# A change to a kernel

A Trainium2 kernel in raw Bass. Each change is traced through the code before it is run; then its result is given, and at the end why.

## The inputs

The reference program's inputs, by name, type and shape:

~~~text
L0_attn_x: float32 [4, 1024, 512]
L0_attn_Wq: float32 [512, 512]
L0_attn_Wk: float32 [512, 512]
L0_attn_Wv: float32 [512, 512]
L0_attn_Wo: float32 [512, 512]
L0_attn_rms_w: float32 [512]
L0_ffn_W_syn: float32 [2048, 512]
L0_ffn_b_syn: float32 [2048]
L0_ffn_W_out: float32 [512, 2048]
L0_ffn_b_out: float32 [512]
L0_ffn_gamma: float32 [512]
L0_ffn_beta: float32 [512]
~~~

## The kernel

This version passes the check below. Parts that the changes do not touch are left out, as marked.

~~~python
from contextlib import ExitStack
import concourse.bass as bass
from concourse import mybir
F32 = mybir.dt.float32
F16 = mybir.dt.float16
BF16 = mybir.dt.bfloat16
I32 = mybir.dt.int32
ALU = mybir.AluOpType
ACT = mybir.ActivationFunctionType
AX = mybir.AxisListType
P = 128
E = 512
H, DH = 16, 32
HG = H // 4
N = 2048
KB = E // P
NB = N // P
TOPK = max(1, int(N * (1.0 - 0.9)))
NT = 32
CHUNKS = 8
RING = 5
XS = 256.0
# ... lines 23 to 25 left out
LN_EPS = 1e-5
RANKS = 32
AIM = 19.5
# ... lines 29 to 34 left out
def build(nc, x, Wq, Wk, Wv, Wo, rms_w, W_syn, b_syn, W_out, b_out, gamma, beta,
          t_rot, t_dmask, t_qdec, t_kdec, t_rc, t_keep, t_ident, t_iota, out):
    ctx = ExitStack()
    with ctx:
        def sb(name, shape, dt):
            return ctx.enter_context(nc.sbuf_tensor(name, shape, dt))[:]
# ... lines 41 to 52 left out
        rc = sb("rc", [P, CHUNKS, HG], F32)
# ... lines 54 to 81 left out
        hl = sb("hl", [P, 2, N], F16)
        xrn = sb("xrn", [P, RING, 2, E], F32)
        xr, xn = xrn[:, :, 0, :], xrn[:, :, 1, :]
# ... lines 85 to 87 left out
        aT = pair_a[:, 0:E].rearrange("p (g c) -> p g c", g=HG)
        sq = pair_a[:, E:2 * E].rearrange("p (g c) -> p g c", g=HG)
        weighed = [Pr[:, 0], Pr[:, 1], aT, sq]
        state = sb("state", [P, P], F32)
# ... lines 92 to 97 stand in the diff
        st6 = sb("st6", [P, 2, 6], F32)
        seed6 = sb("seed6", [P, 4, 6], F32)
        c = sb("c", [P, 64], F32)
        names = {}
        def col(name, n=1):
            k = names.setdefault(name, sum(m for m in widths.values()))
            widths.setdefault(name, n)
            return c[:, k:k + n]
        widths = {}
        mv, ve, r256, nm = col("mv", 2), col("ve"), col("r256"), col("nm")
        mvD, veD, rD = col("mvD", 2), col("veD"), col("rD")
# ... lines 109 to 117 stand in the diff
        tops = col("tops", 5)
        step_up, mant, att_factor, wo_back = col("step_up"), col("mant"), col("att_factor"), col("wo_back")
        failed = fail.bitcast(BF16)[:, 0:1]
        failint = sb("failint", [P, 1], I32)
        pc = sb("pc", [P, 64], F32)
        rmsw = sb("rmsw", [P, KB], F32)
        syn_thr, out_thr = (pc[:, 21:22], pc[:, 22:23]), (pc[:, 46:47], pc[:, 47:48])
        bs16 = cand[:, 1, 0:N // P]
# ... lines 126 to 140 left out
        p_ffn, p_wo = pb("p_ffn"), pb("p_wo")
# ... lines 142 to 148 left out
        S = {k: sem(k) for k in (
            *(f"{w}_loaded{q}" for w in ("syn", "out") for q in range(4)), *(f"qkv_loaded{m}" for m in range(3)),
            "synT0", "synT2", "syn_flip", "syn_flat1", "syn_flat3", "x_flip", *(f"outT{q}" for q in range(4)),
            "ident_loaded", "ident16_ready", "rot_loaded", "b_loaded", "bb_loaded", "rows_loaded", "tables_loaded", "dmask_loaded", "wo_loaded", "constants",
            "qkv_abs", "row_ready", "row_top", "row_all", "qkv_scale", "qkv_whi0", "qkv_whi1", "qkv_whi2", "qkv_wlo",
            "bsyn_max", "bout_ready", "syn_abs", "syn_absv", "syn_sum", "syn_thr", "syn_sign", "syn_tern",
# ... lines 155 to 169 left out
        def wait(eng, name, tile, per, n):
            value = tile.n * per + n
            if value <= 0:
                return
            eng.wait_ge(S[name], value)
        def apart(eng):
            eng.sem_inc(S["passed"], 1)
        def slot(ring, t):
            return ring[:, t.n % RING, :]
# ... lines 179 to 181 left out
        def net(d):
            return slot(xn, d) if d.n >= NT - 3 else y
# ... lines 184 to 187 left out
        T28, T29, T30, T31 = Tile(NT // 2 - 2, 0), Tile(NT // 2 - 2, 1), Tile(NT // 2 - 1, 0), Tile(NT // 2 - 1, 1)
# ... lines 189 to 312 left out
        def _(act):
            def sums(w, parts):
                for q in parts:
# ... lines 316 to 321 left out
                    nc.scalar.activation(signs_b, (out_in if w == "out" else syn_in)[q], ACT.Abs,
                                         accum_out=pc[:, n:n + 1]).then_inc(S[f"{w}_abs"], 1)
# ... lines 324 to 326 left out
            def qkv_sums(m):
# ... lines 328 to 330 left out
                nc.scalar.activation(signs_b, qkv_in[:, m].rearrange("p b d -> p (b d)"), ACT.Abs,
                                     accum_out=pc[:, 24 + m:25 + m]).then_inc(S["qkv_abs"], 1)
            def qkv_high(m):
                act.wait_ge(S["qkv_scale"], m + 1)
                nc.scalar.activation(wqkv[:, 0, :, m * E:(m + 1) * E], qkv_in[:, m], ACT.Copy,
                                     scale=pc[:, 36 + m:37 + m]).then_inc(S[f"qkv_whi{m}"], 1)
            def wo_rows():
                act.wait_ge(S["wo_scaled"], KB)
                act.wait_ge(S["syn_flip"], 4)
                nc.scalar.activation(signs_b, wo_in.rearrange("p b n -> p (b n)"), ACT.Abs,
                                     accum_out=pc[:, 57:58]).then_inc(S["wo_abs"], 1)
            def x_flat(a):
                for l in range(2):
                    act.wait_ge(S["x_flip"], 2 * a.n + l + 1)
                    nc.scalar.activation(xT[:, a.par, KB * l:KB * (l + 1), :].rearrange("p k t -> p (k t)"),
                                         x_flips[a.n][l], ACT.Copy).then_inc(S["xT_ready"], 8)
            def attention_high(u):
# ... lines 348 to 351 left out
                nc.scalar.activation(ahl[:, 0], aT, ACT.Copy).then_inc(S["ah_ready"], 1)
# ... lines 353 to 358 left out
            def out_mean():
                act.wait_ge(S["out_sum"], 1)
                nc.scalar.activation(pc[:, 8:12], rowsums["out"], ACT.Copy, scale=1.0 / (N * E),
                                     accum_out=scale_out).then_inc(S["out_mean"], 1)
            def qkv_out(b, m):
                wait(act, "qkv_done", b, 3, m + 1)
                if m == 0:
                    wait(act, "kv_done", b, 1, -1)
                    wait(act, "vd_ready", b, 1, -1)
# ... lines 368 to 373 stand in the diff
                if a.n == 4:
                    act.wait_ge(S["outT1"], 16)
                nc.scalar.activation(slot(xn, a), slot(xr, a), ACT.Identity, scale=r256,
                                     bias=nm).then_inc(S["xn_ready"], 1)
# ... lines 378 to 380 left out
                nc.scalar.activation(xhl[:, 0, :], slot(xr, a), ACT.Identity, scale=r256,
                                     bias=nm).then_inc(S["xh_ready"], 1)
            def qk_high(b):
                for m in range(2):
                    wait(act, "rot_step", b, 4, 4)
                    wait(act, "kST" if m else "qST", b, 16, 0)
                    nc.scalar.activation(qks[:, m, 0], qk[:, b.par, m * E:(m + 1) * E], ACT.Copy).then_inc(S["qk_hi"], 1)
            def syn_flat(q):
                for g in range(4):
                    act.wait_ge(S["syn_flip"], 2 * q - 2 + g + 1)
                    nc.scalar.activation(wsynT[:, 4 * q + g].rearrange("p k t -> p (k t)"), flips[q][g],
                                         ACT.Copy).then_inc(S["syn_flat3"], 1)
# ... lines 393 to 428 left out
            def first_count(t):
                wait(act, "guess_ready", t, 1, 1)
                wait(act, "z_out", t, 4, 4)
                wait(act, "av_done", t, 1, 0)
                nc.scalar.activation(unused, z[:, t.par, :], ACT.Sign, bias=nt0, accum_out=s1).then_inc(S["sum1"], 1)
            def second_count(t):
                wait(act, "nt_step", t, 5, 2)
                nc.scalar.activation(unused, z[:, t.par, :], ACT.Sign, bias=nt1, accum_out=s2).then_inc(S["sum2"], 1)
            def third_count(t):
                wait(act, "nt_step", t, 5, 5)
# ... lines 439 to 442 left out
                nc.scalar.activation(dst, z[:, t.par, :], ACT.Sign, bias=nt2, scale=BELOW,
                                     accum_out=s3).then_inc(S["sum3"], 1)
            def hidden_high(u, src):
# ... lines 446 to 449 left out
                nc.scalar.activation(hl[:, 0, :], src, ACT.Copy).then_inc(S["hi_ready"], 1)
            def out_normalised(d):
                wait(act, "yst", d, 4, 4)
                nc.scalar.activation(net(d), net(d), ACT.Identity, scale=rD, bias=mrD).then_inc(S["yn_ready"], 1)
            def attention_out(t):
                wait(act, "av_done", t, 1, 1)
                wait(act, "al_ready", t, 1, 0)
                nc.scalar.activation(aT, heads_out, ACT.Copy).then_inc(S["aT_ready"], 1)
                wait(act, "ss_done", t, 1, 0)
# ... lines 459 to 469 stand in the diff
                wait(act, "xT_ready", Tile(1, 0), 16, 16)
                sign("out", out_in[3][:, N // 2:N], halves_3[1], out_thr[1])
                sign("out", out_in[3], out_t[3], out_thr[0])
                attention_out(t)
                qk_high(Tile(0, 1))
                act.wait_ge(S["out_tern2"], 1)
                sign("out", out_in[0], signs_b, out_thr[1])
                act.wait_ge(S["outT2"], 16)
# ... lines 478 to 492 stand in the diff
                sign("out", out_in[1], out_t[1], out_thr[0])
                normalised(a)
                attention_out(t)
                qk_high(b)
            def step(act, i, p):
                a, b, t, u, d = (stage(i, p, k) for k in (2, 1, 0, -1, -2))
                if t.n == 0:
                    first_step()
                    return
# ... lines 502 to 524 stand in the diff
                wait(act, "ffn_done", T31, 1, 0)
# ... lines 526 to 545 stand in the diff
            last_steps()
        @block.gpsimd
        def _(pool):
            nc.gpsimd.memset(mhalf, -0.5).then_inc(S["constants"], 1)
            nc.gpsimd.memset(half, 0.5).then_inc(S["constants"], 1)
# ... lines 551 to 557 stand in the diff
                wait(pool, "xn_ready", a, 1, 1)
                wait(pool, "xh_ready", a, 1, 1)
                nc.gpsimd.tensor_tensor(xhl[:, 1, :], slot(xn, a), xhl[:, 0, :], ALU.subtract).then_inc(S["xl_ready"], 1)
            def biases(a):
                wait(pool, "xl_ready", a, 1, 1)
                nc.gpsimd.tensor_tensor(slot(xn, a), slot(xn, a), boutx, ALU.add).then_inc(S["xnb_ready"], 1)
                nc.gpsimd.tensor_tensor(slot(xr, a), slot(xr, a), bet, ALU.add).then_inc(S["beta_added"], 1)
            def rotary(b):
                wait(pool, "qkv_out", b, 3, 2)
                trig = rot[:, b.n % CHUNKS]
# ... lines 568 to 576 left out
            def rotary_added(b):
# ... lines 578 to 580 left out
                nc.gpsimd.tensor_tensor(q4[:, :, :, 0:8], q4[:, :, :, 0:8], r4, ALU.add).then_inc(S["rot_step"], 1)
            def qk_low(b):
                for m in range(2):
                    wait(pool, "qk_hi", b, 2, m + 1)
                    nc.gpsimd.tensor_tensor(qks[:, m, 1], qk[:, b.par, m * E:(m + 1) * E], qks[:, m, 0],
                                            ALU.subtract).then_inc(S["qk_lo"], 1)
            def q_joined(t):
                wait(pool, "qST", t, 16, 16)
                wait(pool, "inter_done", t, 1, -1)
                nc.gpsimd.tensor_tensor(qTd, qkT[:, 0, 0], qkT[:, 0, 1], ALU.add).then_inc(S["qT_joined"], 1)
# ... lines 591 to 597 stand in the diff
                pool.wait_ge(S["rot_loaded"], 16)
# ... lines 599 to 610 left out
                nc.gpsimd.tensor_tensor(pc[:, 55:56], pc[:, 52:53], half, ALU.pow).then_inc(S["spread_root"], 1)
# ... lines 612 to 614 left out
            def hidden_low(u, src):
                wait(pool, "hi_ready", u, 1, 1)
                wait(pool, "loT", u, 16, 0)
                nc.gpsimd.tensor_tensor(hl[:, 1, :], src, hl[:, 0, :], ALU.subtract).then_inc(S["lo_ready"], 1)
            def attention_low(u):
                wait(pool, "ah_ready", u, 1, 1)
                wait(pool, "w_out", u, 1, 2 if u.n < NT - 1 else 1)
                nc.gpsimd.tensor_tensor(ahl[:, 1], aT, ahl[:, 0], ALU.subtract).then_inc(S["al_ready"], 1)
            def out_root(d):
                wait(pool, "yst", d, 4, 3)
                nc.gpsimd.tensor_tensor(rD, veD, mhalf, ALU.pow).then_inc(S["rD_ready"], 1)
            def squares_added(t):
                wait(pool, "sq_ready", t, 1, 1)
                nc.gpsimd.tensor_tensor(sq[:, 0:2, :], sq[:, 0:2, :], sq[:, 2:4, :], ALU.add).then_inc(S["sq_sum"], 1)
                wait(pool, "sq_sum", t, 2, 1)
                nc.gpsimd.tensor_tensor(sq[:, 0, :], sq[:, 0, :], sq[:, 1, :], ALU.add).then_inc(S["sq_sum"], 1)
            def out_scaled(d):
                wait(pool, "yn_ready", d, 1, 1)
                nc.gpsimd.tensor_tensor(net(d), net(d), gam, ALU.mult).then_inc(S["yg_ready"], 1)
            def out_added(d):
# ... lines 635 to 638 left out
                nc.gpsimd.tensor_tensor(final(d), net(d), slot(xr, d), ALU.add).then_inc(S["out_ready"], 1)
            def out_threshold():
                pool.wait_ge(S["out_mean"], 1)
                nc.gpsimd.tensor_scalar(out_thr[0], scale_out, 1e-8, 0.5, ALU.add, ALU.mult).then_inc(S["out_thr"], 1)
                pool.wait_ge(S["out_thr"], 1)
                nc.gpsimd.tensor_scalar(out_thr[1], out_thr[0], -1.0, 1.0, ALU.mult, ALU.mult).then_inc(S["out_thr"], 1)
            def step(pool, i, p):
# ... lines 646 to 648 left out
                wait(pool, "qkv_out", t, 3, 3)
                wait(pool, "kv_done", t, 1, 0)
                if t.n == 0:
                    pool.wait_ge(S["tables_loaded"], 5 * 16)
# ... lines 653 to 669 stand in the diff
                if u:
                    hidden_low(u, z[:, u.par, :])
# ... lines 672 to 677 stand in the diff
                    rotary_added(b)
                    wait(pool, "fail_ready", t, 1, 1)
                if a:
                    low_half(a)
                if d:
                    out_root(d)
                if t.n == 0:
# ... lines 685 to 687 left out
                    nc.gpsimd.tensor_scalar(boutx, boutx, XS, 1.0, ALU.mult, ALU.mult).then_inc(S["bout_ready"], 1)
                    pool.wait_ge(S["bout_ready"], 1)
# ... lines 690 to 696 stand in the diff
                    squares_added(t)
                    if b.n < NT - 1:
                        rotary_added(b)
                if d and b.n < NT - 1:
# ... lines 701 to 703 left out
            def last_steps():
                root_of_squares(T30)
                wait(pool, "h_ready", T30, 1, 1)
                out_scaled(T28)
                out_added(T28)
# ... lines 709 to 719 stand in the diff
                out_scaled(T30)
                out_added(T30)
                out_root(T31)
# ... lines 723 to 726 left out
        def _(pe):
            after = {(1, 0): ("qkv_out", 2), (1, 1): ("qkv_out", 3), (0, 3): ("qkv_out", 6), (0, 4): ("qkv_out", 5),
                     (1, 3): ("z_out", 4), (1, 4): ("z_out", 3)}
            def row_flipped(k):
# ... lines 731 to 736 left out
                nc.tensor.transpose(p_ffn[0:1, at:at + P], pc[:, c0:c0 + 1], ident).then_inc(S["row_ready"], 1)
# ... lines 738 to 768 left out
            def projection(b, n, between=None):
# ... lines 770 to 793 left out
                bank = proj[(b.par + (n if n < 3 else 3 + turn(b, n - 3))) % 2]
                for m, (k, w) in enumerate(pairs):
# ... lines 796 to 799 left out
                    last = nc.tensor.matmul(bank, xT[:, b.par, k, :], w, start=m == 0, stop=m == len(pairs) - 1)
                last.then_inc(S["qkv_done" if n < 3 else "z_done"], 1)
# ... lines 802 to 808 stand in the diff
                row_spread(0)
# ... lines 810 to 1020 left out
        def _(dve):
            done = [0]
            def then(ins):
                done[0] += 1
                ins.then_inc(S["seed"], 1)
                dve.wait_ge(S["seed"], done[0])
# ... lines 1027 to 1037 left out
            def qkv_factor(m):
                dve.wait_ge(S["row_all"], m + 1)
                bound, pow_, scale = pc[:, 27 + m:28 + m], pc[:, 33 + m:34 + m], pc[:, 36 + m:37 + m]
# ... lines 1041 to 1079 left out
            def biases():
                dve.wait_ge(S["b_loaded"], 16)
                then(nc.vector.tensor_reduce(pc[:, 40:41], bs16, AX.X, ALU.max))
                then(nc.vector.tensor_reduce(pc[:, 42:43], bs16, AX.X, ALU.min))
                then(nc.vector.tensor_scalar(pc[:, 42:43], pc[:, 42:43], -1.0, None, ALU.mult))
                nc.vector.tensor_tensor(pc[:, 40:41], pc[:, 40:41], pc[:, 42:43], ALU.max).then_inc(S["bsyn_max"], 1)
# ... lines 1086 to 1092 left out
            def syn_weights():
# ... lines 1094 to 1100 left out
                then(nc.vector.reciprocal(pc[:, 44:45], pc[:, 43:44]))
                nc.vector.tensor_scalar(pc[:, 44:45], pc[:, 44:45], 16384.0, None, ALU.mult).then_inc(S["gb_scale"], 1)
                dve.wait_ge(S["gb_scale"], 1)
                then(nc.vector.scalar_tensor_tensor(gs, scale_syn, 0.5 / XS, pc[:, 44:45], ALU.mult, ALU.mult))
# ... lines 1105 to 1107 left out
                    nc.vector.tensor_copy(wsynT[:, 4 + g].rearrange("p k t -> p (k t)"),
                                          flips[1][g]).then_inc(S["syn_flat1"], 1)
# ... lines 1110 to 1119 stand in the diff
            def z_chunk(b, n):
                wait(dve, "z_done", b, 4, turn(b, n) + 1)
                if n == 0:
                    wait(dve, "lo_ready", b, 1, -1)
                nc.vector.scalar_tensor_tensor(z[:, b.par, n * 512:(n + 1) * 512], proj[(b.par + 3 + turn(b, n)) % 2], gs,
                                               gb[:, n * 512:(n + 1) * 512], ALU.mult, ALU.add).then_inc(S["z_out"], 1)
# ... lines 1126 to 1128 left out
            def prologue():
# ... lines 1130 to 1143 left out
                dve.wait_ge(S["tables_loaded"], 5 * 16)
                dve.wait_ge(S["gb_ready"], 1)
                for n in (0, 1, 3, 2):
                    z_chunk(first, n)
                    wait(dve, "z_out", first, 4, turn(first, n) + 1)
                    then(nc.vector.bn_stats(seed6[:, n, :], z[:, 0, n * 512:(n + 1) * 512]))
                    if n == 3:
                        row_topped(4)
                then(nc.vector.bn_aggr(pc[:, 50:52], seed6))
# ... lines 1153 to 1159 stand in the diff
                wo_factor()
            def wo_high():
                dve.wait_ge(S["wo_factor"], 1)
                nc.vector.tensor_scalar(wo[:, 0], wo_in, pc[:, 58:59], None, ALU.mult).then_inc(S["wo_high"], 1)
            def wo_low():
                dve.wait_ge(S["wo_high"], 1)
                dve.wait_ge(S["wo_factor"], 1)
                nc.vector.scalar_tensor_tensor(wo[:, 1], wo_in, pc[:, 58:59], wo[:, 0], ALU.mult,
                                               ALU.subtract).then_inc(S["wo_low"], 1)
            def ternary_of_signs(q, n):
                dve.wait_ge(S["out_sign"], n)
                if q < 3:
                    nc.vector.tensor_tensor(out_t[q], out_t[q], signs_b, ALU.add).then_inc(S[f"out_tern{q}"], 1)
                else:
                    for l in range(2):
                        part = out_t[q][:, l * N // 2:(l + 1) * N // 2]
                        nc.vector.tensor_tensor(part, part, halves_3[l], ALU.add).then_inc(S["out_tern3"], 1)
            def probs(t, i):
                wait(dve, "scores_done", t, 1, 1)
                if i < 2:
                    wait(dve, *(("sum2", t, 1, 1) if t.n == NT - 1 else ("sum3", t, 1, 1)))
# ... lines 1181 to 1200 left out
            def attention_normalised(u):
                wait(dve, "factors_spread", u, 1, 1)
                wait(dve, "aT_ready", u, 1, 1)
                spread = p_wo[:, P:2 * P].unsqueeze(1).to_broadcast([P, HG, P])
                nc.vector.scalar_tensor_tensor(aT, spread, AS, aT, ALU.mult, ALU.mult).then_inc(S["an_ready"], 1)
            def segments(t, k):
                wait(dve, "w_out", t, 1, 1)
                wait(dve, "top_step", t, 12, 0)
                for n in range(4 * k, 4 * k + 4):
                    nc.vector.max(cand[:, 0, 8 * n:8 * n + 8], masked[:, n * SEG:(n + 1) * SEG]).then_inc(S["seg_done"], 1)
            def flags(u, counted):
                wait(dve, "fail_all", u, 1, 1)
# ... lines 1213 to 1219 stand in the diff
                wait(dve, "ss_done", u, 1, 1)
                nc.vector.tensor_scalar(veR, sbank[0][:, 0:1], 1.0 / E, LN_EPS, ALU.mult, ALU.add).then_inc(S["veR_ready"], 1)
            def threshold(u):
                wait(dve, "fail_count", u, 1, 1)
                missed = dve.value_load(failint[0:1, 0:1])
                with dve.If(missed > 0):
                    wait(dve, "seg_done", u, 16, 16)
                    nc.vector.tensor_copy(masked, z[:, u.par, :]).then_inc(S["general"], 1)
                    with dve.Fori(0, TOPK // 8) as r:
# ... lines 1229 to 1238 left out
                    nc.vector.tensor_copy(val, fb8[:, TOPK % 8 - 1:TOPK % 8]).then_inc(S["general"], 1)
# ... lines 1240 to 1242 left out
                nc.vector.tensor_scalar(thr, val, 0.0, None, ALU.max).then_inc(S["thr_ready"], 1)
            def next_guess(u):
                nc.vector.tensor_scalar(vq, val, -0.25, None, ALU.mult).then_inc(S["guess_step"], 1)
                wait(dve, "guess_step", u, 1, 1)
                nc.vector.scalar_tensor_tensor(nt0, nt0, 0.75, vq, ALU.mult, ALU.add).then_inc(S["guess_ready"], 1)
            def hidden(u, dst):
# ... lines 1249 to 1266 stand in the diff
                if d.n < NT - 3:
# ... lines 1268 to 1287 stand in the diff
                wait(dve, "sum3", t, 1, 1)
                nc.vector.tensor_scalar(rank, s3, -0.5, TOPK - N / 2, ALU.mult, ALU.add).then_inc(S["top_step"], 1)
                wait(dve, "seg_done", t, 16, 16)
                nc.vector.tensor_reduce(m8, cand[:, 0, :].rearrange("p (s k) -> p s k", k=8)[:, :, 7], AX.X,
                                        ALU.max).then_inc(S["top_step"], 1)
                for r in range(RANKS // 8):
                    if r == 2 and between:
                        between()
                    nc.vector.max(top[:, 8 * r:8 * r + 8], cand[:, r % 2, :]).then_inc(S["top_step"], 1)
                    if r < RANKS // 8 - 1:
                        wait(dve, "top_step", t, 12, 3 + 2 * r)
                        nc.vector.match_replace(cand[:, (r + 1) % 2, :], top[:, 8 * r:8 * r + 8], cand[:, r % 2, :],
                                                -BIG).then_inc(S["top_step"], 1)
                        wait(dve, "top_step", t, 12, 4 + 2 * r)
                wait(dve, "top_step", t, 12, 9)
# ... lines 1303 to 1324 stand in the diff
                dve.wait_ge(S["dmask_loaded"], 16)
                probs(t, 0)
                probs(t, 1)
                z_chunk(b, 0)
# ... lines 1329 to 1332 left out
                z_chunk(b, 1)
                segments(t, 3)
                ternary_of_signs(3, 5)
                selection(t)
# ... lines 1337 to 1349 stand in the diff
                segments(t, 2)
# ... lines 1351 to 1354 left out
                z_chunk(b, 0)
                probs(t, 2)
                dve.wait_ge(S["out_mean"], 1)
                then(nc.vector.scalar_tensor_tensor(so, scale_out, 0.5 * XS / 16384.0, pc[:, 43:44], ALU.mult,
# ... lines 1359 to 1365 left out
            def step(dve, i, p):
# ... lines 1367 to 1370 left out
                z_chunk(t, 3)
# ... lines 1372 to 1377 left out
                hidden(u, z[:, u.par, :])
# ... lines 1379 to 1408 stand in the diff
                segments(t, 3)
                selection(t)
                z_chunk(b, 2)
# ... lines 1412 to 1415 left out
            def last_low(q):
                dve.wait_ge(S["hq_high"], q + 1)
                nc.vector.tensor_tensor(hT[:, NB + 4 * q:NB + 4 * q + 4, :].rearrange("p b t -> p (b t)"), h_flips[q],
                                        hT[:, 4 * q:4 * q + 4, :].rearrange("p b t -> p (b t)"),
                                        ALU.subtract).then_inc(S["hq_low"], 1)
            def last_steps():
                z_chunk(T31, 3)
                flags(T30, p_wo[0:1, 0:1])
                state_moved(T30)
                mean_square(T30)
                threshold(T30)
# ... lines 1427 to 1437 stand in the diff
                probs(T31, 1)
# ... lines 1439 to 1442 left out
                attention_added(T30)
                segments(T31, 2)
# ... lines 1445 to 1467 stand in the diff
                wait(dve, "xnb_ready", T31, 1, 1)
                for l in range(2):
                    part = last[:, l * E // 2:(l + 1) * E // 2]
                    wait(dve, "ffn_done", T31, 1, l + 1)
                    nc.vector.scalar_tensor_tensor(part, half_ffn[l], so, part, ALU.mult, ALU.add).then_inc(S["y_ready"], 1)
                    wait(dve, "y_ready", T31, 1, l + 1)
                    nc.vector.bn_stats(st6[:, l, :], part).then_inc(S["half_stat"], 1)
                dve.wait_ge(S["half_stat"], 2)
                nc.vector.bn_aggr(mvD, st6).then_inc(S["yst"], 2)
                wait(dve, "yst", T31, 4, 2)
                nc.vector.tensor_scalar(veD, mvD[:, 1:2], LN_EPS * XS * XS, None, ALU.add).then_inc(S["yst"], 1)
                wait(dve, "yst", T31, 4, 3)
                nc.vector.scalar_tensor_tensor(last, last, mvD[:, 0:1], gam, ALU.subtract, ALU.mult).then_inc(S["t_ready"], 1)
                dve.wait_ge(S["t_ready"], 1)
                wait(dve, "rD_ready", T31, 1, 1)
                wait(dve, "att_added", T31, 1, 1)
                nc.vector.scalar_tensor_tensor(last, last, rD, slot(xr, T31), ALU.mult, ALU.add).then_inc(S["out_ready"], 1)
# ... lines 1485 to 1489 left out
def tables():
# ... lines 1491 to 1506 left out
    rc = keep[:, :, None] * np.repeat(rg.T ** 128.0, DH, axis=0)[:, None, :]
# ... lines 1508 to 1533 left out
~~~

## The check

Each version is built for the chip and then run in the instruction-level simulator with its race detector on. The run must end, and the outputs must be finite and agree with the reference within bounds. A version can fail by a data race, a semaphore race, a deadlock, NaN or inf, wrong values, a read of memory that it has not written, or a refusal by the build. The simulator fills memory that was never written with NaN and refuses most reads of bytes that still belong to an earlier tile. The race detector takes semaphore waits and drains, with what follows from them, as order. Queue order serves between TensorE's matmuls and transposes, except in the row-tile case below; on another engine it does not order a compute instruction's write after an earlier compute instruction's read, whatever the distance. It also counts as data races, when nothing orders them, two engines on one PSUM bank and 32-partition quadrant, reads included; two matmuls from different row tiles of one tiling mode into one bank and quadrant; and two Pool instructions in which different Q7 cores both read or both write the same 16 partitions, the cores being counted from each operand's start partition. A wait on an engine's compute instruction covers its earlier compute instructions. Most reads of SBUF or PSUM bytes last written under another tensor's name are refused, padding included.

## Change 1, to the kernel above

~~~diff
--- before.py
+++ after.py
@@ -92,6 +92,7 @@
         kvs = sb("kvs", [P, P], F32)
         pair_b = sb("pair_b", [P, 2 * E], F32)
         y, o = pair_b[:, 0:E], pair_b[:, E:2 * E]
+        dump_x, dump_y = sb("dump_x", [P, E], BF16), sb("dump_y", [P, E], BF16)
         cand = sb("cand", [P, 2, SEGS * 8], F32)
         top = sb("top", [P, RANKS], F32)
         sel = sb("sel", [P, RANKS], F32)
@@ -109,9 +110,12 @@
         mrD = col("mrD")
         veR, rstdR = col("veR"), col("rstdR")
         mhalf, half = col("mhalf"), col("half")
+        xsum, xmean, xvar, eps_x = (col(k) for k in ("xsum", "xmean", "xvar", "eps_x"))
+        ysum, ymean, yvar, eps_y = (col(k) for k in ("ysum", "ymean", "yvar", "eps_y"))
+        none_left, crowded = col("none_left"), col("crowded")
         nt0, nt1, pre, nt2, t2 = (col(k) for k in ("nt0", "nt1", "pre", "nt2", "t2"))
         s1, s2, s3, rank, val, m8, fail, thr = (col(k) for k in ("s1", "s2", "s3", "rank", "val", "m8", "fail", "thr"))
-        ndh, off, vq = col("ndh"), col("off"), col("vq")
+        ndh, noff, vq = col("ndh"), col("noff"), col("vq")
         gs, so, ppp = col("gs"), col("so"), col("ppp")
         scale_syn, scale_out = col("scale_syn"), col("scale_out")
         fb8 = col("fb8", 8)
@@ -368,6 +372,52 @@
                 dst = qk[:, b.par, m * E:(m + 1) * E] if m < 2 else v[:, b.par, :]
                 nc.scalar.activation(dst, proj[(b.par + m) % 2], ACT.Copy,
                                      scale=QS / (WS * XS)).then_inc(S["qkv_out"], 1)
+            def row_stats(a):
+                act.wait_ge(S[f"x_loaded{a.par}"], a.half * 16 + 16)
+                nc.scalar.activation(dump_x, slot(xr, a), ACT.Copy, accum_out=xsum).then_inc(S["ln_stat"], 1)
+                wait(act, "ln_stat", a, 4, 1)
+                nc.scalar.activation(xmean, xsum, ACT.Copy, scale=-1.0 / E).then_inc(S["ln_stat"], 1)
+                wait(act, "ln_stat", a, 4, 2)
+                nc.scalar.activation(dump_x, slot(xr, a), ACT.Square, bias=xmean, accum_out=xvar).then_inc(S["ln_stat"], 1)
+                wait(act, "ln_stat", a, 4, 3)
+                nc.scalar.activation(ve, xvar, ACT.Identity, scale=1.0 / (E * XS * XS), bias=eps_x).then_inc(S["ln_stat"], 1)
+            def row_shift(a):
+                wait(act, "r256_ready", a, 1, 1)
+                nc.scalar.activation(nm, xmean, ACT.Copy, scale=r256).then_inc(S["nm_ready"], 1)
+            def out_stats(d):
+                wait(act, "y_ready", d, 1, 1)
+                nc.scalar.activation(ymean, ysum, ACT.Copy, scale=-1.0 / E).then_inc(S["yst"], 1)
+                wait(act, "yst", d, 4, 1)
+                nc.scalar.activation(dump_y, net(d), ACT.Square, bias=ymean, accum_out=yvar).then_inc(S["yst"], 1)
+                wait(act, "yst", d, 4, 2)
+                nc.scalar.activation(veD, yvar, ACT.Identity, scale=1.0 / E, bias=eps_y).then_inc(S["yst"], 1)
+            def out_shift(d):
+                wait(act, "rD_ready", d, 1, 1)
+                nc.scalar.activation(mrD, ymean, ACT.Copy, scale=rD).then_inc(S["yst"], 1)
+            def state_scaled(t):
+                wait(act, "state_ready", t, 1, 0)
+                if t.n == 0:
+                    act.wait_ge(S["constants"], 7)
+                    act.wait_ge(S["tables_loaded"], 5 * 16)
+                for g in range(HG):
+                    head = slice(g * DH, (g + 1) * DH)
+                    nc.scalar.activation(kvs[:, head], state[:, head], ACT.Copy,
+                                         scale=rc[:, t.n % CHUNKS, g:g + 1]).then_inc(S["kvs_ready"], 1)
+            def search_begun(t):
+                wait(act, "guess_ready", t, 1, 1)
+                nc.scalar.activation(pre, nt0, ACT.Identity, bias=noff).then_inc(S["nt_step"], 1)
+            def guess_moved(t):
+                wait(act, "sum1", t, 1, 1)
+                wait(act, "nt_step", t, 5, 1)
+                nc.scalar.activation(nt1, s1, ACT.Identity, scale=ndh, bias=pre).then_inc(S["nt_step"], 1)
+            def guess_settled(t):
+                wait(act, "nt_step", t, 5, 2)
+                nc.scalar.activation(pre, nt1, ACT.Identity, bias=noff).then_inc(S["nt_step"], 1)
+                wait(act, "sum2", t, 1, 1)
+                wait(act, "nt_step", t, 5, 3)
+                nc.scalar.activation(nt2, s2, ACT.Identity, scale=ndh, bias=pre).then_inc(S["nt_step"], 1)
+                wait(act, "nt_step", t, 5, 4)
+                nc.scalar.activation(t2, nt2, ACT.Copy, scale=-1.0).then_inc(S["nt_step"], 1)
             def normalised(a):
                 wait(act, "nm_ready", a, 1, 1)
                 wait(act, "y_ready", a, 1, -RING + 1)
@@ -459,11 +509,15 @@
                 nc.scalar.activation(sq, heads_out, ACT.Square).then_inc(S["sq_ready"], 1)
             def first_step():
                 t = Tile(0, 0)
+                search_begun(t)
                 first_count(t)
+                guess_moved(t)
                 second_count(t)
+                guess_settled(t)
                 out_mean()
                 normalised(Tile(1, 0))
                 third_count(t)
+                state_scaled(t)
                 sign("out", out_in[2], signs_b, out_thr[1])
                 sign("out", out_in[2], out_t[2], out_thr[0])
                 sign("out", out_in[3][:, 0:N // 2], halves_3[0], out_thr[1])
@@ -478,15 +532,19 @@
                 sign("out", out_in[0], out_t[0], out_thr[0])
             def second_step():
                 a, b, t, u = Tile(1, 1), Tile(1, 0), Tile(0, 1), Tile(0, 0)
+                search_begun(t)
+                first_count(t)
+                guess_moved(t)
                 diagonal(u)
-                first_count(t)
                 second_count(t)
+                guess_settled(t)
                 qkv_out(b, 0)
                 hidden_high(u, z[:, u.par, :])
                 attention_high(u)
                 qkv_out(b, 1)
                 third_count(t)
                 qkv_out(b, 2)
+                state_scaled(t)
                 act.wait_ge(S["out_tern0"], 1)
                 sign("out", out_in[1], signs_b, out_thr[1])
                 act.wait_ge(S["outT0"], 16)
@@ -502,23 +560,28 @@
                 if t.n == 1:
                     second_step()
                     return
+                search_begun(t)
+                first_count(t)
+                guess_moved(t)
                 diagonal(u)
-                first_count(t)
+                second_count(t)
+                guess_settled(t)
+                qkv_out(b, 0)
                 hidden_high(u, z[:, u.par, :])
-                if t.n == 2:
-                    second_count(t)
-                qkv_out(b, 0)
-                if t.n > 2:
-                    second_count(t)
+                qkv_out(b, 1)
                 attention_high(u)
-                qkv_out(b, 1)
                 third_count(t)
+                qkv_out(b, 2)
+                state_scaled(t)
                 if a:
+                    row_stats(a)
+                out_stats(d)
+                if a:
+                    row_shift(a)
                     normalised(a)
-                qkv_out(b, 2)
-                if d:
-                    out_normalised(d)
                 attention_out(t)
+                out_shift(d)
+                out_normalised(d)
                 qk_high(b)
             def last_high(q):
                 act.wait_ge(S["hq_flip"], q + 1)
@@ -526,20 +589,27 @@
                 nc.scalar.activation(hT[:, 4 * q:4 * q + 4, :].rearrange("p b t -> p (b t)"), h_flips[q],
                                      ACT.Copy).then_inc(S["hq_high"], 1)
             def last_steps():
+                search_begun(T31)
+                first_count(T31)
+                guess_moved(T31)
                 diagonal(T30)
-                first_count(T31)
                 second_count(T31)
+                guess_settled(T31)
                 attention_high(T30)
                 hidden_high(T30, z[:, 0, :])
                 third_count(T31)
+                out_stats(T29)
                 attention_out(T31)
+                out_shift(T29)
                 diagonal(T31)
                 attention_high(T31)
                 last_high(0)
                 last_high(1)
                 out_normalised(T29)
+                out_stats(T30)
                 last_high(2)
                 last_high(3)
+                out_shift(T30)
                 out_normalised(T30)
             prologue()
             run_steps(act, step)
@@ -551,7 +621,9 @@
             nc.gpsimd.memset(ones, 1.0).then_inc(S["constants"], 1)
             nc.gpsimd.memset(ones16, 1.0).then_inc(S["constants"], 1)
             nc.gpsimd.memset(state, 0.0).then_inc(S["constants"], 1)
-            pool.wait_ge(S["constants"], 5)
+            nc.gpsimd.memset(eps_x, LN_EPS / (XS * XS)).then_inc(S["constants"], 1)
+            nc.gpsimd.memset(eps_y, LN_EPS * XS * XS).then_inc(S["constants"], 1)
+            pool.wait_ge(S["constants"], 7)
             def power(dst, src, name):
                 nc.gpsimd.tensor_tensor(dst, src, mhalf, ALU.pow).then_inc(S[name], 1)
             def low_half(a):
@@ -591,7 +663,7 @@
             def prologue():
                 first, second = Tile(0, 0), Tile(0, 1)
                 for a in (first, second):
-                    wait(pool, "ln_stat", a, 3, 3)
+                    wait(pool, "ln_stat", a, 4, 4)
                     power(r256, ve, "r256_ready")
                     low_half(a)
                 pool.wait_ge(S["qkv_wlo"], 3)
@@ -653,17 +725,13 @@
                 nc.gpsimd.tensor_tensor(vd.rearrange("p (h e) -> p h e", h=H),
                                         v[:, t.par, :].rearrange("p (h e) -> p h e", h=H),
                                         kdec.unsqueeze(2).to_broadcast([P, H, DH]), ALU.mult).then_inc(S["vd_ready"], 1)
-                wait(pool, "state_ready", t, 1, 0)
-                k = rc[:, t.n % CHUNKS, :]
-                nc.gpsimd.tensor_tensor(kvs.rearrange("p (g e) -> p g e", g=HG), state.rearrange("p (g e) -> p g e", g=HG),
-                                        k.unsqueeze(2).to_broadcast([P, HG, DH]), ALU.mult).then_inc(S["kvs_ready"], 1)
                 if t.n == 1:
                     wait(pool, "h_ready", u, 1, 1)
                     biases(t)
                 if t.n > 0:
                     q_joined(t)
-                if a:
-                    wait(pool, "ln_stat", a, 3, 3)
+                if a and t.n < 2:
+                    wait(pool, "ln_stat", a, 4, 4)
                     power(r256, ve, "r256_ready")
                 if t.n == 0:
                     out_threshold()
@@ -672,6 +740,11 @@
                     attention_low(u)
                 if t.n == 2:
                     biases(t)
+                if a and t.n > 1:
+                    wait(pool, "ln_stat", a, 4, 4)
+                    power(r256, ve, "r256_ready")
+                if t.n > 1:
+                    biases(b)
                 if t.n == 1:
                     rotary(b)
                     squares_added(t)
@@ -690,7 +763,6 @@
                     biases(t)
                     squares_added(t)
                 if t.n > 1:
-                    biases(b)
                     rotary(b)
                     if b.n == NT - 1:
                         rotary_added(b)
@@ -709,11 +781,11 @@
                 q_joined(T31)
                 attention_low(T30)
                 hidden_low(T30, z[:, 0, :])
+                out_root(T29)
                 squares_added(T31)
                 root_of_squares(T31)
                 pool.wait_ge(S["hq_ready"], 1)
                 attention_low(T31)
-                out_root(T29)
                 out_scaled(T29)
                 out_added(T29)
                 out_root(T30)
@@ -802,7 +874,7 @@
             def prologue():
                 first, second = Tile(0, 0), Tile(0, 1)
                 pe.wait_ge(S["ident_loaded"], 16)
-                pe.wait_ge(S["constants"], 5)
+                pe.wait_ge(S["constants"], 7)
                 pe.wait_ge(S["ident16_ready"], 1)
                 x_flipped(first)
                 row_flipped(0)
@@ -1110,10 +1182,10 @@
             def row_stats(a):
                 dve.wait_ge(S[f"x_loaded{a.par}"], a.half * 16 + 16)
                 nc.vector.bn_stats(st6[:, 0, :], slot(xr, a)).then_inc(S["ln_stat"], 1)
-                wait(dve, "ln_stat", a, 3, 1)
+                wait(dve, "ln_stat", a, 4, 1)
                 nc.vector.bn_aggr(mv, st6[:, 0:1, :]).then_inc(S["ln_stat"], 1)
-                wait(dve, "ln_stat", a, 3, 2)
-                nc.vector.tensor_scalar(ve, mv[:, 1:2], LN_EPS, 1.0 / (XS * XS), ALU.add, ALU.mult).then_inc(S["ln_stat"], 1)
+                wait(dve, "ln_stat", a, 4, 2)
+                nc.vector.tensor_scalar(ve, mv[:, 1:2], LN_EPS, 1.0 / (XS * XS), ALU.add, ALU.mult).then_inc(S["ln_stat"], 2)
             def row_shift(a):
                 wait(dve, "r256_ready", a, 1, 1)
                 nc.vector.tensor_scalar(nm, mv[:, 0:1], r256, -1.0, ALU.mult, ALU.mult).then_inc(S["nm_ready"], 1)
@@ -1153,7 +1225,7 @@
                 nc.vector.tensor_scalar(pc[:, 52:53], pc[:, 51:52], 1e-30, None, ALU.max).then_inc(S["spread"], 1)
                 dve.wait_ge(S["spread_root"], 1)
                 then(nc.vector.tensor_scalar(ndh, pc[:, 55:56], -0.5 / 359.4, None, ALU.mult))
-                then(nc.vector.tensor_scalar(off, pc[:, 55:56], 0.5 / 359.4 * (N - 2 * (TOPK - AIM)), None, ALU.mult))
+                then(nc.vector.tensor_scalar(noff, pc[:, 55:56], -0.5 / 359.4 * (N - 2 * (TOPK - AIM)), None, ALU.mult))
                 then(nc.vector.tensor_scalar(pc[:, 56:57], pc[:, 50:51], -1.0, None, ALU.mult))
                 nc.vector.scalar_tensor_tensor(nt0, pc[:, 55:56], -1.2816, pc[:, 56:57], ALU.mult,
                                                ALU.add).then_inc(S["guess_ready"], 1)
@@ -1213,7 +1285,7 @@
                 nc.vector.tensor_copy(failint[0:1, 0:1], counted).then_inc(S["fail_count"], 1)
             def state_moved(u):
                 wait(dve, "kv_done", u, 1, 1)
-                wait(dve, "kvs_ready", u, 1, 1)
+                wait(dve, "kvs_ready", u, 4, 4)
                 kp = keep[:, u.n % CHUNKS:u.n % CHUNKS + 1]
                 nc.vector.scalar_tensor_tensor(state, sbank[2][:, 0:P], kp, kvs, ALU.mult, ALU.add).then_inc(S["state_ready"], 1)
             def mean_square(u):
@@ -1249,18 +1321,6 @@
                 wait(dve, "thr_ready", u, 1, 1)
                 nc.vector.scalar_tensor_tensor(dst, z[:, u.par, :], thr, z[:, u.par, :], ALU.is_ge,
                                                ALU.mult).then_inc(S["h_ready"], 1)
-            def first_step(t):
-                wait(dve, "sum1", t, 1, 1)
-                wait(dve, "nt_step", t, 5, 1)
-                nc.vector.tensor_scalar(nt1, s1, ndh, pre, ALU.mult, ALU.add).then_inc(S["nt_step"], 1)
-            def second_step(t):
-                wait(dve, "nt_step", t, 5, 2)
-                nc.vector.tensor_scalar(pre, nt1, off, None, ALU.subtract).then_inc(S["nt_step"], 1)
-                wait(dve, "sum2", t, 1, 1)
-                wait(dve, "nt_step", t, 5, 3)
-                nc.vector.tensor_scalar(nt2, s2, ndh, pre, ALU.mult, ALU.add).then_inc(S["nt_step"], 1)
-                wait(dve, "nt_step", t, 5, 4)
-                nc.vector.tensor_scalar(t2, nt2, -1.0, None, ALU.mult).then_inc(S["nt_step"], 1)
             def network_out(d):
                 wait(dve, "ffn_done", d, 1, 1)
                 wait(dve, "xnb_ready", d, 1, 1)
@@ -1268,20 +1328,13 @@
                     wait(dve, "out_ready", d, 1, 0)
                 if d.n == 0:
                     dve.wait_ge(S["out_tern1"], 1)
-                nc.vector.scalar_tensor_tensor(net(d), p_ffn, so, slot(xn, d), ALU.mult, ALU.add).then_inc(S["y_ready"], 1)
-            def out_stats(d):
-                wait(dve, "y_ready", d, 1, 1)
-                nc.vector.bn_stats(st6[:, 1, :], net(d)).then_inc(S["yst"], 1)
-            def out_moments(d):
-                wait(dve, "yst", d, 4, 1)
-                nc.vector.bn_aggr(mvD, st6[:, 1:2, :]).then_inc(S["yst"], 1)
-                wait(dve, "yst", d, 4, 2)
-                nc.vector.tensor_scalar(veD, mvD[:, 1:2], LN_EPS * XS * XS, None, ALU.add).then_inc(S["yst"], 1)
-            def out_shift(d):
-                wait(dve, "rD_ready", d, 1, 1)
-                nc.vector.tensor_scalar(mrD, mvD[:, 0:1], rD, -1.0, ALU.mult, ALU.mult).then_inc(S["yst"], 1)
+                wait(dve, "yst", d, 4, 0)
+                nc.vector.scalar_tensor_tensor(net(d), p_ffn, so, slot(xn, d), ALU.mult, ALU.add,
+                                               accum_out=ysum).then_inc(S["y_ready"], 1)
             def below(t):
                 wait(dve, "nt_step", t, 5, 5)
+                if t.n == 0:
+                    dve.wait_ge(S["wo_low"], 1)
                 nc.vector.scalar_tensor_tensor(masked, z[:, t.par, :], t2, z[:, t.par, :], ALU.is_le,
                                                ALU.mult).then_inc(S["w_out"], 1)
             def selection(t, between=None):
@@ -1303,22 +1356,16 @@
                 nc.vector.scalar_tensor_tensor(sel, iota, rank, top, ALU.is_equal, ALU.mult,
                                                accum_out=val).then_inc(S["top_step"], 1)
                 wait(dve, "top_step", t, 12, 10)
-                nc.vector.tensor_scalar(pre, val, 0.0, None, ALU.is_le).then_inc(S["top_step"], 1)
-                nc.vector.tensor_scalar(s1, m8, val, None, ALU.is_gt).then_inc(S["top_step"], 1)
+                nc.vector.tensor_scalar(none_left, val, 0.0, None, ALU.is_le).then_inc(S["top_step"], 1)
+                nc.vector.tensor_scalar(crowded, m8, val, None, ALU.is_gt).then_inc(S["top_step"], 1)
                 wait(dve, "top_step", t, 12, 12)
-                nc.vector.tensor_scalar(failed, pre, s1, None, ALU.max).then_inc(S["fail_ready"], 1)
-            def search_begun(t):
-                wait(dve, "guess_ready", t, 1, 1)
-                nc.vector.tensor_scalar(pre, nt0, off, None, ALU.subtract).then_inc(S["nt_step"], 1)
+                nc.vector.tensor_scalar(failed, none_left, crowded, None, ALU.max).then_inc(S["fail_ready"], 1)
             def initial_step():
                 t, b, a = Tile(0, 0), Tile(0, 1), Tile(1, 0)
                 row_stats(a)
-                search_begun(t)
                 wo_high()
-                first_step(t)
                 row_shift(a)
                 wo_low()
-                second_step(t)
                 below(t)
                 segments(t, 0)
                 segments(t, 1)
@@ -1337,13 +1384,10 @@
                 z_chunk(b, 2)
             def following_step():
                 t, b, a, u = Tile(0, 1), Tile(1, 0), Tile(1, 1), Tile(0, 0)
-                search_begun(t)
-                first_step(t)
                 row_stats(a)
                 attention_normalised(u)
                 ternary_of_signs(0, 7)
                 row_shift(a)
-                second_step(t)
                 below(t)
                 segments(t, 0)
                 segments(t, 1)
@@ -1379,30 +1423,17 @@
                 if t.n == 1:
                     following_step()
                     return
-                if a:
-                    row_stats(a)
-                search_begun(t)
-                first_step(t)
-                if a:
-                    row_shift(a)
-                if d:
-                    network_out(d)
-                    out_stats(d)
+                network_out(d)
                 attention_normalised(u)
-                if d:
-                    out_moments(d)
-                second_step(t)
                 below(t)
                 segments(t, 0)
                 segments(t, 1)
                 q_decayed(t)
                 probs(t, 0)
                 probs(t, 1)
-                z_chunk(b, 0)
                 probs(t, 2)
                 probs(t, 3)
-                if d:
-                    out_shift(d)
+                z_chunk(b, 0)
                 segments(t, 2)
                 z_chunk(b, 1)
                 attention_added(u)
@@ -1427,11 +1458,8 @@
                 next_guess(T30)
                 factors(T30)
                 hidden(T30, z[:, 0, :])
-                search_begun(T31)
-                first_step(T31)
                 network_out(T29)
                 attention_normalised(T30)
-                second_step(T31)
                 below(T31)
                 q_decayed(T31)
                 probs(T31, 0)
@@ -1445,23 +1473,17 @@
                 segments(T31, 3)
                 selection(T31, lambda: mean_square(T31))
                 factors(T31)
-                out_stats(T29)
                 attention_normalised(T31)
                 flags(T31, sbank[0][0:1, 1:2])
                 threshold(T31)
                 last_hidden(0)
-                out_moments(T29)
                 network_out(T30)
                 last_hidden(1)
-                out_shift(T29)
                 last_low(0)
                 last_hidden(2)
                 last_low(1)
                 last_hidden(3)
-                out_stats(T30)
-                out_moments(T30)
                 last_low(2)
-                out_shift(T30)
                 last_low(3)
                 attention_added(T31)
                 last = net(T31)
~~~

### Trace

**Step 1. The diff in order.**
- SBUF: `dump_x` and `dump_y` are added, 1 KiB per partition each. `c` gains ten one-wide columns, and `off` becomes `noff`.
- ACT gains `row_stats`, `row_shift`, `out_stats`, `out_shift`, `state_scaled`, `search_begun`, `guess_moved` and `guess_settled`. They touch `ln_stat`, `nm_ready`, `yst`, `kvs_ready` and `nt_step`.
- ACT's first, second, general and last steps are reordered around them.
- Pool: two more memsets bring `constants` to 7. The `kvs` product leaves, `ln_stat` goes to 4 per tile, and `power`, `biases(b)` and `out_root(T29)` move.
- PE: `constants` 5 becomes 7.
- DVE: `row_stats` adds 4 in all. `noff` is negated, `state_moved` waits for 4 per tile, the search and output statistics leave, and `network_out` gains `accum_out=ysum` and a `yst` wait.
- DVE: `below` waits for `wo_low`, the fail flags get their own columns, and the steps are reordered. T31's DVE tail on `yst` is unchanged.

**Step 2. Do the columns fit `c`?** Widths: 5 (mv, ve, r256, nm), 4 (mvD, veD, rD), mrD 1, veR/rstdR 2 and mhalf/half 2 make 14. The new ones add 10, giving 24. Then 5, 8, 3, 3, 2 and 8 give 53; tops gives 58; the last four give 62. That is within 64. The SBUF total cannot be formed, and growth is 2 KiB.

**Step 3. Are the formulas the same?** `xmean` = −mean, so `Square` with `bias=xmean` sums (x−mean)². `ve` = that/(E·XS²) + LN_EPS/XS², equal to (var+eps)/XS². `nm` = −mean·r256. For y, `veD` = yvar/E + LN_EPS·XS². `pre = nt0 + noff` equals the old `nt0 - off`. `t2` = −nt2. `kvs` is scaled per group of 32 columns, the same mapping as the broadcast. The values agree. Scale and bias are [P,1] pointers or immediates, which the Trainium skill's ScalarE page allows.

**Step 4. Who writes the new bytes first?** `eps_x` and `eps_y` are memset on Pool under `constants`. ACT waits `constants` ≥ 7 in `state_scaled(Tile(0,0))`, before its first use at t=2. `noff` is written before `guess_ready`, which `search_begun` awaits. `ysum` is written before `y_ready`. Each is covered.

**Step 5. The row statistics on ACT.** At t=2, a is tile 4. DVE has brought `ln_stat` to 16 over tiles 0 to 3, and ACT waits 17, 18 and 19. ACT passed `nm_ready` for tile 3, which follows `r256_ready` and `ln_stat` 16, so these increments cannot mix. Is rewriting `nm` safe against ACT's own read in `normalised(a-1)`? `row_shift` waits `r256_ready` for a, which Pool gives after `low_half(a-1)` waited `xn_ready` and `xh_ready`. That chain orders the write. `ve`, `xvar` and `xsum` follow the same chain or the `ln_stat` waits. `dump_x` is rewritten only after `ln_stat` 1, and then after 3 of the tile before.

**Step 6. The search.** All five `nt_step` increments are now ACT's. For t=5 the waits run 26, 27, 28, 29, 30. `pre` is overwritten at `nt_step` 3 only after wait 2. `t2` is rewritten after `guess_ready(t)`, which DVE issues after `below(t-1)` on its queue with `w_out` waits between. `s1` no longer serves the fail flag, so DVE does not write a column ACT owns.

**Step 7. `kvs_ready`.** ACT's write waits `state_ready` ≥ t.n, after DVE's last read of `kvs`. DVE waits 4·u+4. Any PE use of `kvs` lies in the left-out lines and cannot be judged.

**Step 8. Deadlock in a middle step?** Take t=10, d=8, a=12. DVE's `network_out(8)` needs `yst` ≥ 32, tile 7's four, which ACT gave in step 9. ACT: `out_stats(8)` waits `y_ready` 9, the first thing DVE does. Pool reaches `power` for tile 12 after hidden and attention lows, whose ACT partners come before `row_stats`. ACT's `out_shift(8)` needs Pool's `out_root(8)`, which sits behind `low_half(12)`, fed by `normalised(12)` earlier on ACT. No printed cycle appears. The tail for T29 follows likewise: `out_root(T29)` is before `squares_added(T31)`, and `out_stats(T29)` is before `attention_out(T31)`.

**Step 9. `yst` at its last handover.** Through T30, ACT makes all four increments: T30 takes it 120 → 121, 122, 123 in `out_stats(T30)`, then 124 in `out_shift(T30)`. `out_normalised(T30)` waits `wait(act, "yst", d, 4, 4)`, value 124. For T31, though, DVE still does `nc.vector.bn_aggr(mvD, st6).then_inc(S["yst"], 2)`. Formerly both tiles' increments came from DVE, in sequence. Can DVE's +2 now land while the semaphore stands at 123? That would give 125 and satisfy ACT's wait before `mrD` is written.

**Step 10. Is there an order between them?** ACT's tail is `out_stats(T30)`, `last_high(2)`, `last_high(3)`, `out_shift(T30)`, `out_normalised(T30)`. DVE's `last_low(3)` waits `hq_high` ≥ 4, which covers ACT only up to `last_high(3)`, one place short of `out_shift(T30)`. DVE then runs `attention_added(T31)`, whose body is not printed, waits `xnb_ready` for T31 (Pool `biases` in step t=30, earlier), `ffn_done` for T31, its own `y_ready`, and `half_stat`. `ffn_done` comes from PE through the hidden halves, with `hq_low` as the last known input. PE's lines are left out, but its matmul has no data need of `mrD` or `yn_ready`. The waits on `rD_ready` for T31 and `att_added` come after the increment.
DVE's next wait, 126, does require all of T30's four, since 123+2 = 125. That protects DVE afterwards, but it comes after the increment in question. ACT's `mrD` write waits `rD_ready` for T30, from Pool's `out_root(T30)` behind `out_added(T29)`; nothing there involves DVE's `bn_aggr` either. The two increments are unordered, and a wait at 124 can be met by either.

**Step 11. Neighbouring counters.** `y_ready` for T31 is raised by DVE after `network_out(T30)`, and ACT's wait of 31 precedes `last_high(3)`, so it is settled. `rD` for T31 is written after Pool waited `yn_ready` for T30. `veD` for T31 is written after 126. These close.

**Step 12. Weighing.** In time, the small `out_shift(T30)` probably finishes before T31's network product, so values would come out right. The race detector, however, goes by ordering through waits, and the printed lines give none between ACT's fourth T30 increment and DVE's +2. The forecast is a semaphore race on `yst` near the end. The remaining doubt is a left-out wait in PE's tail or in `attention_added`.

Verdict before the run: it fails with a semaphore race (chance of passing: 14 in 100).

### Result

The version failed with a semaphore race.

~~~text
SemaphoreRace: DVE (I-17347) increments semaphore 237:yst from 124 to 126 and is not ordered after Activation (I-3246)'s wait for it >= 124, which can be met by Activation (I-3244) (incremented it to 124) and also by this update: on hardware the wait may pass after either.
~~~

## Trying a fix

Steps 9 and 10 found it: the DVE update from 124 to 126 is T31's `bn_aggr` with +2, and Activation's wait for 124 is `out_normalised(T30)`, meant for the increment of `out_shift(T30)`. The +2 must be ordered after T30's four counts.

~~~diff
--- before.py
+++ after.py
@@ -1496,4 +1496,5 @@
                     nc.vector.bn_stats(st6[:, l, :], part).then_inc(S["half_stat"], 1)
                 dve.wait_ge(S["half_stat"], 2)
+                wait(dve, "yst", T31, 4, 0)
                 nc.vector.bn_aggr(mvD, st6).then_inc(S["yst"], 2)
                 wait(dve, "yst", T31, 4, 2)
~~~

The new DVE wait asks for 4 · 31 = 124, so the +2 follows every increment that ACT's wait counted, which makes it safe. No cycle shows: ACT's fourth T30 count needs Pool's `out_root(T30)` and `last_high(3)`, whose inputs come before this DVE line. The later targets 126 and 127 stay the same. The remaining risk is a fault that the first message hid, in the reordered search or in left-out lines using `kvs`. Chance of passing: 84 in 100.

The patched version passed the check.

The pass confirms that waiting for T30's four `yst` counts is enough order for the +2, although DVE is not made to wait until ACT's own wait has passed; the patched version was not run on a chip. The patch cures the fault. It gives up only the overlap of T31's `bn_aggr` with `out_shift(T30)`, since the next DVE wait already needed all four. The doubt about left-out `kvs` lines was marked as one, and the check bore out none of it.

## Why change 1 failed

The rule that decides the case is the race detector's for a wait on at least a count: an increment that the wait did not count is safe when it is ordered after the wait, or after the increments that the wait counted. DVE's last printed link to ACT's tail gave neither.

The old kernel had the same +2 and the same wait. There all these increments were DVE's, with T30's `out_shift` ahead of T31's `bn_aggr`.

A chip could be harmed (not run): if DVE's +2 lands before `out_shift(T30)` completes, the wait passes early and `out_normalised(T30)` may read `mrD` before it lands. The Trainium skill's VectorE page reports such stale same-engine reads, including a ScalarE accumulator output used as the next `scale`.

The trace in hindsight. The forecast was right. Steps 9 and 10 decided it. One aside is false. Step 8 says `y_ready` 9 is "the first thing DVE does"; the general step prints `z_chunk(t, 3)` and `hidden(u, z[:, u.par, :])` before `network_out(d)`. Its deadlock answer still held, since the patched version passed. Steps 7 and 10 leaned on left-out lines: any PE use of `kvs`, PE's tail, and the body of `attention_added`. The message settles that nothing there orders the increment; the patched version, in which the `kvs` lines are unchanged, settles the `kvs` doubt for the check.

To carry over. When a change moves part of a semaphore's increments to another engine, take each increment, moved or left on the old engine, and check that it is ordered after the waits on the lower values, or after the increments that those waits count, above all in the hand-written last tile.
